# A change to a kernel

A Trainium2 kernel in raw Bass. Each change is traced through the code before it is run; then its result is given, and at the end why.

## The inputs

The reference program's inputs, by name, type and shape:

~~~text
L0_attn_x: float32 [1, 4096, 256]
L0_attn_in_proj_w: float32 [256, 512]
L0_attn_in_proj_b: float32 [512]
L0_attn_conv_w: float32 [256, 1, 3]
L0_attn_conv_b: float32 [256]
L0_attn_logit_a: float32 [256]
L0_attn_ssm_b: float32 [256]
L0_attn_ssm_c: float32 [256]
L0_attn_ssm_d: float32 [256]
L0_attn_out_proj_w: float32 [256, 256]
L0_attn_out_proj_b: float32 [256]
L0_attn_ln_w: float32 [256]
L0_attn_ln_b: float32 [256]
L0_ffn_W1: float32 [256, 1024]
L0_ffn_b1: float32 [1024]
L0_ffn_W2: float32 [1024, 256]
L0_ffn_b2: float32 [256]
L1_attn_w_qkv: float32 [768, 256]
L1_attn_w_out: float32 [256, 256]
L1_attn_b_out: float32 [256]
L1_ffn_slot_query: float32 [1, 16, 256]
L1_ffn_d_Wq: float32 [256, 256]
L1_ffn_d_Wk: float32 [256, 256]
L1_ffn_d_Wv: float32 [256, 256]
L1_ffn_d_Wo: float32 [256, 256]
L1_ffn_d_bq: float32 [256]
L1_ffn_d_bk: float32 [256]
L1_ffn_d_bv: float32 [256]
L1_ffn_d_bo: float32 [256]
L1_ffn_c_Wq: float32 [256, 256]
L1_ffn_c_Wk: float32 [256, 256]
L1_ffn_c_Wv: float32 [256, 256]
L1_ffn_c_Wo: float32 [256, 256]
L1_ffn_c_bq: float32 [256]
L1_ffn_c_bk: float32 [256]
L1_ffn_c_bv: float32 [256]
L1_ffn_c_bo: float32 [256]
L1_ffn_e_ln_g: float32 [16, 256]
L1_ffn_e_ln_b: float32 [16, 256]
L1_ffn_e_W1: float32 [16, 256, 1024]
L1_ffn_e_b1: float32 [16, 1024]
L1_ffn_e_Wg: float32 [16, 256, 1024]
L1_ffn_e_bg: float32 [16, 1024]
L1_ffn_e_W2: float32 [16, 1024, 256]
L1_ffn_e_b2: float32 [16, 256]
~~~

## The kernel

This version passes the check below. Parts that the changes do not touch are left out, as marked.

~~~python
import numpy as np
import concourse.bass as bass
from concourse import mybir
from contextlib import ExitStack
f32 = mybir.dt.float32
bf16 = mybir.dt.bfloat16
ALU = mybir.AluOpType
ACT = mybir.ActivationFunctionType
AX = mybir.AxisListType
ds = bass.ds
P = 128
T = 4096
D = 256
KD = D // P
TILES = T // P
CH = 512
NCH = T // CH
TPC = CH // P
F = 1024
KF = F // P
H = 16
HD = D // H
E = 16
PAIRS = H * E
# ... lines 25 to 31 stand in the diff
Q_PART = (0, 0, 0, 1, 1, 2)
K_PART = (0, 1, 2, 0, 1, 0)
QK_ROWS = TERMS * HD
ROWS = QK_ROWS + SPLITS
HALF = T // 2
# ... lines 37 to 46 left out
class Steps:
    def __init__(self, engine, sem, base=0):
        self.engine, self.sem, self.at = engine, sem, base
    def add(self, instruction):
        instruction.then_inc(self.sem, 1)
        self.at = self.at + 1
    def wait(self):
        self.engine.wait_ge(self.sem, self.at)
    def wait_alone(self):
        self.wait()
        self.engine.sem_inc(self.sem, 1)
        self.at = self.at + 1
def constants():
    half = HD // 2
    inv = (1.0 / np.float32(10000.0) ** (np.arange(0, HD, 2, dtype=np.float32) / np.float32(HD))).astype(np.float32)
    ang = (np.arange(T, dtype=np.float32)[:, None] * inv[None, :]).astype(np.float32)
    cos, sin = np.cos(ang).astype(np.float32), np.sin(ang).astype(np.float32)
    rope = np.zeros((P, 2, T), np.float32)
# ... lines 65 to 68 left out
    e = np.arange(P)
    head_of = (np.arange(KD)[None, :, None] * P + e[:, None, None]) // HD
    mask = (head_of == np.arange(H)[None, None, :]).astype(np.float32)
    slot = (e[:, None] % E == np.arange(E)[None, :]).astype(np.float32)
    pick = np.zeros((P, GROUPS, 4), np.float32)
# ... lines 74 to 76 left out
    return {"c_rope": rope, "c_ident": np.eye(P, dtype=np.float32), "c_mask": mask, "c_slot": slot, "c_pick": pick}
def build(nc, A, out, stop=99):
    with ExitStack() as ctx:
        program(nc, A, out, ctx, stop)
def program(nc, A, out, ctx, stop):
    taken = set()
    def sb(name, shape, dt=f32, stack=ctx):
        name += "_again" * (name in taken)
        taken.add(name)
        return stack.enter_context(nc.sbuf_tensor(name, shape, dt))
    sems = {}
    def sem(name):
        if name not in sems:
            sems[name] = ctx.enter_context(nc.semaphore(name))
        return sems[name]
# ... lines 92 to 98 left out
    ident = sb("ident", [P, P])
    identb = sb("identb", [P, P], bf16)
    mask = sb("mask", [P, KD, H])
    slotsel = sb("slotsel", [P, E])
    pick = sb("pick", [P, GROUPS, 4])
    ones = sb("ones", [1, P])
    zeros = sb("zeros", [P, D])
    SLOT_W = ("d_Wq", "d_WkT", "d_Wv", "d_Wo", "c_WqT", "c_Wk", "c_Wv", "c_Wo")
    dW = {n: sb(n, [P, KD, D]) for n in SLOT_W}
    cols = sb("cols", [P, 6, KD])
    rows16 = sb("rows16", [E, 5, D])
    eb = sb("eb", [P, 2, GROUPS, KF, 4])
    bo_half = sb("bo_half", [P, D])
    pool_q = sb("pool_q", [P, KD, PAIRS])
    pool_c = sb("pool_c", [P, 2])
    ps = ctx.enter_context(nc.psum_tensor("ps", [P, 8, CH], f32))
    front = [0, 0]
    def norm_tiles(dst, chunk, src=None, m=None, r=None):
        src, m, r = src or X, m or mv, r or rstd
        for t in range(TPC):
            k = chunk * TPC + t
            last = nc.vector.tensor_scalar(dst[:, t:t + 1, :], src[:, ds(k, 1), :], m[:, ds(k, 1), 0:1],
                                           r[:, ds(k, 1)], ALU.subtract, ALU.mult)
        return last
    def transposes(nchunk):
        for k in range(KD):
            for t in range(TPC):
                last = nc.tensor.transpose(ps[:, k, t * P:(t + 1) * P], nchunk[:, t, k * P:(k + 1) * P], ident[:, :])
        return last
    def stats(dve, steps, chunk, src=None, m=None):
# ... lines 129 to 137 left out
        steps.wait()
        steps.add(nc.vector.tensor_scalar(m[:, ds(chunk * TPC, TPC), :], mv4[:, :, :], 1.0, None, ALU.mult))
# ... lines 140 to 145 left out
    def ffn(inst, W):
# ... lines 147 to 149 left out
        w1, w2, b1, b2h, nbuf, nT, hT = (W[k] for k in ("w1", "w2", "b1", "b2h", "nbuf", "nT", "hT"))
        Hb, mvH, rH, lnw, lnb = (W[k] for k in ("Hb", "mvH", "rH", "lnw", "lnb"))
        with nc.Block() as block:
            if inst == 0:
                @block.sync
                def _(sp):
                    xv = A["x"].rearrange("a (n p) d -> (a p) n d", p=P)
# ... lines 157 to 159 left out
                    sp.dma_start(ident[:, :], A["c_ident"]).then_inc(sem("ident_loaded"), 16)
                    sp.dma_start(w1[:, :, :], A["W1"].rearrange("(k p) f -> p k f", p=P)).then_inc(sem("w1_loaded"), 16)
                    load_x(1)
                    sp.dma_start(b1[:, :], A["b1"]).then_inc(sem("b_loaded"), 16)
                    sp.dma_start(b2h[:, :], A["b2"].partition_broadcast(P)).then_inc(sem("b_loaded"), 16)
                    sp.dma_start(w2[:, :, :], A["W2"].rearrange("(k p) f -> p k f", p=P)).then_inc(sem("w2_loaded"), 16)
                    for n in range(2, NCH):
                        load_x(n)
                    later = [(W["win"], A["in_proj_w"].rearrange("(k p) f -> p k f", p=P)),
                             (W["wo"], A["out_proj_w"].rearrange("(k p) f -> p k f", p=P)),
                             (W["c0"], A["ssm_cols"]), (W["ob"], A["out_proj_b"].partition_broadcast(P)),
                             (W["lnw"], A["ln_w"].partition_broadcast(P)), (W["lnb"], A["ln_b"].partition_broadcast(P)),
                             (mask, A["c_mask"]), (slotsel, A["c_slot"]), (pick, A["c_pick"]), (cols, A["cols"]),
                             (rows16, A["rows16"]), (eb, A["eb"]), (bo_half, A["c_bo"].partition_broadcast(P)),
                             ]
                    later += [(dW[n], A[n].rearrange("(k p) f -> p k f", p=P)) for n in SLOT_W]
# ... lines 176 to 254 left out
            def _(dve):
# ... lines 256 to 265 left out
                if inst == 0:
# ... lines 267 to 270 left out
                    s.wait()
                    dve.sem_inc(sem("const_ready"), 1)
                    for n in range(2):
                        dve.wait_ge(sem(f"x_loaded{n}"), 16)
                        stats(dve, s, n)
                        s.wait()
                        dve.sem_inc(sem("chunk_stats"), 1)
                else:
# ... lines 279 to 283 left out
                    for n in range(2):
                        dve.wait_ge(sem("fin_done"), n + 1)
                        stats(dve, s, n)
                        s.wait()
# ... lines 288 to 294 left out
                def turned(n, par):
                    dve.wait_ge(sem("transposed"), base + n + 1)
                    nc.vector.tensor_copy(nT[:, par, :, :], ps[:, 0:2, :]).then_inc(sem("nT_ready"), 1)
                def chunk(n, par):
# ... lines 299 to 307 left out
                    steps.wait()
# ... lines 309 to 311 left out
                    steps.wait()
                    nc.vector.scalar_tensor_tensor(xc, ps[:, 6:8, :].rearrange("p b (t d) -> p (b t) d", d=D),
                                                   0.5, xc, ALU.mult, ALU.add).then_inc(sem("x_updated"), 1)
# ... lines 315 to 321 left out
                if inst == 0:
# ... lines 323 to 328 left out
                    s.wait()
# ... lines 330 to 332 left out
    def scan_layer(W):
# ... lines 334 to 336 left out
        nbuf, nT, win, wo, c0, ob = (W[k] for k in ("nbuf", "nT", "win", "wo", "c0", "ob"))
        uT, Hb, mvH = (W[k] for k in ("uT", "Hb", "mvH"))
        BU, BV, W0, W1, W2, CB, LOGIT, SB, SC, SD = range(10)
        with ExitStack() as s2:
# ... lines 341 to 350 left out
            with nc.Block() as block:
                @block.scalar
                def _(act):
# ... lines 354 to 356 left out
                    def turned(n, par):
                        act.wait_ge(sem("transposed"), base + n + 1)
                        nc.scalar.activation(nT[:, par, :, :], ps[:, 0:2, :], ACT.Copy).then_inc(sem("nT_ready"), 1)
# ... lines 360 to 450 left out
                def _(dve):
# ... lines 452 to 456 left out
                    s.wait()
# ... lines 458 to 463 left out
                    s.wait()
# ... lines 465 to 469 left out
                    def convolve(n, par):
# ... lines 471 to 475 left out
                        steps.wait()
# ... lines 477 to 479 left out
                    def scan(n, par):
                        dve.wait_ge(sem("bv_ready"), n + 1)
                        dve.wait_ge(sem("y_done"), n + 1)
                        for k in range(KD):
                            steps.add(nc.vector.tensor_tensor_scan(hs[:, par, k, :], decays[:, k, :], bv[par][:, k, :],
                                                                   hs[:, 1 - par, k, CH - 1:CH], ALU.mult, ALU.add))
                        steps.wait()
                        dve.wait_ge(sem("dv_ready"), n + 1)
                        for k in range(KD):
                            i = nc.vector.scalar_tensor_tensor(vT[:, k, ds(n * CH, CH)], hs[:, par, k, :], col(SC, k), dv[par][:, k, :],
                                                               ALU.mult, ALU.add)
# ... lines 491 to 511 left out
                    def gate(n, par):
                        dve.wait_ge(sem("gate_ready"), n + 1)
                        chunk = n % NCH
                        nc.vector.tensor_tensor(oT[:, par, :, :], cols_of(chunk), uT[:, ds(chunk, 1), :, :].rearrange("p a k c -> p (a k) c"),
                                                ALU.mult).then_inc(sem("gated"), 1)
                    def residual(n, par):
                        norm_tiles(rn[:, par], n % NCH).then_inc(sem("rn_ready"), 1)
                    def output(n, par):
# ... lines 520 to 527 left out
                        gsteps.wait()
# ... lines 529 to 536 left out
    def slots(inst):
        n8 = inst * NCH
        first = inst == 0
        with ExitStack() as s3:
            ring = sb("ring", [P, RING, 4 * F], stack=s3)
            nbuf = sb("s_nbuf", [P, 2, TPC, D], stack=s3)
            nT = sb("s_nT", [P, 2, KD, CH], stack=s3)
            zs = sb("zs", [P, KD, PAIRS], stack=s3)
            rsum = sb("rsum", [P, 2], stack=s3)
            pool_pairs(inst, n8, first, ring, nbuf, nT, zs, rsum)
            xq = sb("xq", [P, KD, PAIRS], stack=s3)
            xb = sb("xb", [1, PAIRS], stack=s3)
            xm = sb("xm", [P, KD, D], stack=s3)
            experts(inst, ring, zs, rsum, xq, xb, xm)
            cross(inst, n8, nbuf, nT, xq, xb, xm)
    def unit_loads(sp, inst, units):
        for u in units:
            g, kind, half = u // 6, u // 2 % 3, u % 2
            use = inst * 4 * 6 + u
            if use >= RING:
                sp.wait_ge(sem("unit_used"), use - RING + 1)
            dst = ring_of[0][:, u % RING, :]
            if kind < 2:
                src = A[("e_W1", "e_Wg")[kind]].rearrange("(j g) (k p) f -> g k p j f", g=GROUPS, p=P)[g, half]
                sp.dma_start(dst.rearrange("p (j f) -> p j f", j=4), src).then_inc(sem(f"unit_loaded{u % RING}"), 16)
            else:
                src = A["e_W2"].rearrange("(j g) (h p c) d -> g h p j (c d)", g=GROUPS, h=2, c=4)[g, half]
                sp.dma_start(dst.rearrange("p (j f) -> p j f", j=4), src).then_inc(sem(f"unit_loaded{u % RING}"), 16)
    ring_of = [None]
    def pool_pairs(inst, n8, first, ring, nbuf, nT, zs, rsum):
        ring_of[0] = ring
        base, nbase = front
        front[0] += NCH + 1
# ... lines 570 to 584 stand in the diff
                    unit_loads(sp, inst, range(RING))
                @block.scalar
                def _(act):
                    root()
                    act.preload_act_table(ACT.Exp)
                    def turned(n, par):
                        act.wait_ge(sem("transposed"), base + n + 1)
                        nc.scalar.activation(nT[:, par, :, :], ps[:, 0:2, :], ACT.Copy).then_inc(sem("nT_ready"), 1)
                    def chunk(n, par):
                        turned(n + 1, 1 - par)
                        act.wait_ge(sem("pool_scored"), n8 + n + 1)
                        nc.scalar.activation(scores[:, :, ds(n * CH, CH)], ps[:, 2 + 2 * par:4 + 2 * par, :],
                                             ACT.Copy).then_inc(sem("scores_saved"), 1)
                    turned(0, 0)
                    with act.Fori(0, NCH // 2) as i:
# ... lines 600 to 608 stand in the diff
                    weigh(0, 0)
                    with act.Fori(0, NCH // 2) as i:
                        weigh(2 * i + 1, 1)
                        weigh(2 * i + 2, 0)
                @block.tensor
                def _(pe):
                    if first:
                        for k in range(KD):
                            i = nc.tensor.transpose(ps[:, 7, k * E:(k + 1) * E], rows16[:, 0, k * P:(k + 1) * P], ident[0:E, 0:E])
                        i.then_inc(sem("fold_pe"), 1)
                        pe.wait_ge(sem("fold_dve"), 1)
                        for c in range(KD):
                            for k in range(KD):
                                i = nc.tensor.matmul(ps[:, 6, c * E:(c + 1) * E], dW["d_Wq"][:, k, c * P:(c + 1) * P],
# ... lines 623 to 625 left out
                        for c in range(KD):
                            for k in range(KD):
                                i = nc.tensor.matmul(ps[:, 7, c * PAIRS:(c + 1) * PAIRS], dW["d_WkT"][:, k, c * P:(c + 1) * P],
                                                     qb[:, k, :], start=(k == 0), stop=(k == KD - 1))
                        for c in range(2):
                            for k in range(KD):
                                i = nc.tensor.matmul(ps[:, 6, c:c + 1], qb[:, k, c * P:(c + 1) * P], cols[:, 1, k:k + 1],
# ... lines 633 to 639 left out
                    def chunk(n, par):
# ... lines 641 to 643 left out
                        for c in range(2):
                            for k in range(KD):
                                i = nc.tensor.matmul(ps[:, 2 + 2 * par + c, :], pool_q[:, k, c * P:(c + 1) * P],
                                                     nT[:, par, k, :], start=(k == 0), stop=(k == KD - 1))
                        i.then_inc(sem("pool_scored"), 1)
                    turn(0, 0)
                    with pe.Fori(0, NCH // 2) as i:
                        chunk(2 * i, 0)
                        chunk(2 * i + 1, 1)
                    def turn_probs(n, par):
                        pe.wait_ge(sem("weighed"), inst * (NCH + 1) + n + 1)
# ... lines 655 to 661 stand in the diff
                        pe.wait_ge(sem("normed"), nbase + NCH + 2 + n + 1)
                        for t in range(TPC):
                            for c in range(KD):
                                i = nc.tensor.matmul(ps[:, 6 + c, 0:PAIRS], nbuf[:, par, t, c * P:(c + 1) * P], probT[:, par, t, :],
                                                     start=False, stop=False)
                        i.then_inc(sem("pooled"), 1)
                    for c in range(KD):
                        nc.tensor.matmul(ps[:, 6 + c, 0:PAIRS], ident[:, :], zeros[:, :], start=True, stop=False)
# ... lines 670 to 675 left out
                    for c in range(KD):
                        i = nc.tensor.matmul(ps[:, 6 + c, 0:PAIRS], ident[:, :], zeros[:, :], start=False, stop=True)
                    i.then_inc(sem("pool_summed"), 1)
                @block.vector
                def _(dve):
                    s = Steps(dve, sem("pool_start"), inst * 5)
                    if first:
                        f = Steps(dve, sem("fold_step"))
                        dve.wait_ge(sem("fold_pe"), 1)
                        nc.vector.tensor_copy(sqT[:, :, :], ps[:, 7, 0:KD * E].rearrange("p (k e) -> p k e", k=KD)).then_inc(sem("fold_dve"), 1)
                        dve.wait_ge(sem("fold_pe"), 2)
                        for k in range(KD):
                            f.add(nc.vector.tensor_scalar(sqT[:, k, :], ps[:, 6, k * E:(k + 1) * E], cols[:, 0, k:k + 1], None, ALU.add))
                        f.wait()
                        for k in range(KD):
                            i = nc.vector.tensor_tensor(qb[:, k, :].rearrange("p (h s) -> p h s", h=H),
                                                        sqT[:, k, None, :].to_broadcast([P, H, E]),
                                                        mask[:, k, :, None].to_broadcast([P, H, E]), ALU.mult)
# ... lines 694 to 701 left out
                    def chunk(n, par):
# ... lines 703 to 705 left out
                        nc.vector.tensor_reduce(mx8[:, :, ds(n, 1)], scores[:, :, ds(n * CH, CH)], AX.X, ALU.max).then_inc(sem("chunk_max"), 1)
# ... lines 707 to 711 left out
                    s.wait()
                    s.add(nc.vector.tensor_tensor(mx[:, :], mx[:, :], pool_c[:, :], ALU.add))
                    s.wait()
                    s.add(nc.vector.tensor_tensor(nb[:, :], pool_c[:, :], mx[:, :], ALU.subtract))
                    s.wait()
                    nc.vector.tensor_scalar(nb[:, :], nb[:, :], SCALE, None, ALU.mult).then_inc(sem("shift_ready"), 1)
                    dve.wait_ge(sem("transposed"), base + NCH + 1)
                    norm_tiles(nbuf[:, 0], 0).then_inc(sem("normed"), 1)
                    def evacuate(n, par):
                        dve.wait_ge(sem("prob_turned"), inst * (NCH + 1) + n + 1)
                        nc.vector.tensor_copy(probT[:, par, :, :], ps[:, 2 + 2 * par:4 + 2 * par, :].rearrange("p b (t e) -> p (b t) e", e=PAIRS)).then_inc(sem("probT_ready"), 1)
# ... lines 723 to 732 left out
                    s.wait()
                    s.add(nc.vector.reciprocal(rsum[:, :], ssum[:, :]))
                    dve.wait_ge(sem("pool_summed"), inst + 1)
                    nc.vector.tensor_copy(zs[:, :, :], ps[:, 6:8, 0:PAIRS])
    def experts(inst, ring, zs, rsum, xq, xb, xm):
        W = dW
        with ExitStack() as s5:
            rm = sb("rm", [P, 2, D], stack=s5)
            aT = sb("aT", [P, KD, E], stack=s5)
            o16 = sb("o16", [E, D], stack=s5)
            h16 = sb("h16", [E, D], stack=s5)
            s16 = sb("s16", [E, 6], stack=s5)
            m16 = sb("m16", [E, 2], stack=s5)
            r16 = sb("r16", [E, 1], stack=s5)
            hT = sb("e_hT", [P, KD, 32], stack=s5)
            ug = sb("ug", [P, 2, F], stack=s5)
            ua = sb("ua", [P, 2, KF, 4], stack=s5)
            ac = sb("ac", [P, KF, 4], stack=s5)
            ys = sb("ys", [P, F], stack=s5)
            y16 = sb("y16", [E, D], stack=s5)
            oT = sb("e_oT", [P, KD, E], stack=s5)
            kv = sb("kv", [P, 2, KD, E], stack=s5)
            kb = sb("kb", [P, 2, KD, PAIRS], stack=s5)
            a0, p0, v0, g0 = inst * 2, inst * 6, inst * 9, inst * GROUPS
            with nc.Block() as block:
                @block.sync
                def _(sp):
                    unit_loads(sp, inst, range(RING, UNITS))
                    sp.wait_ge(sem("y_rows"), inst + 1)
                    sp.dma_start(y16[:, :], ys[0:P:32, :].rearrange("j (g d) -> j g d", g=GROUPS)).then_inc(sem("y_loaded"), 16)
                @block.scalar
                def _(act):
                    act.wait_ge(sem("o_var"), inst + 1)
                    nc.scalar.activation(r16[:, :], m16[:, 1:2], ACT.Sqrt, bias=eps[0:E, :]).then_inc(sem("o_root"), 1)
                    act.preload_act_table(ACT.Silu)
# ... lines 768 to 774 left out
                def _(pe):
# ... lines 776 to 780 left out
                    pe.wait_ge(sem("slot_dve"), v0 + 1)
                    for c in range(KD):
                        for k in range(2):
                            i = nc.tensor.matmul(ps[:, 1, c * E:(c + 1) * E], rm[:, k, c * P:(c + 1) * P], slotsel[:, :],
                                                 start=(k == 0), stop=(k == 1))
                    i.then_inc(sem("slot_pe"), 1)
                    pe.wait_ge(sem("slot_dve"), v0 + 2)
                    for k in range(KD):
                        i = nc.tensor.matmul(ps[0:E, 2, 0:D], aT[:, k, :], W["d_Wo"][:, k, :], start=(k == 0), stop=(k == KD - 1))
                    i.then_inc(sem("slot_pe"), 1)
                    pe.wait_ge(sem("slot_dve"), v0 + 3)
                    for k in range(KD):
                        i = nc.tensor.transpose(ps[:, 7, k * E:(k + 1) * E], h16[:, k * P:(k + 1) * P], ident[0:E, 0:E])
                    i.then_inc(sem("slot_pe"), 1)
                    pe.wait_ge(sem("slot_dve"), v0 + 4)
                    u = 0
                    def arrived():
                        before = inst * ((UNITS - u % RING + RING - 1) // RING)
                        pe.wait_ge(sem(f"unit_loaded{u % RING}"), 16 * (before + u // RING + 1))
                    for g in range(GROUPS):
                        for m in range(2):
                            if g or inst:
                                pe.wait_ge(sem(("u_saved", "g_saved")[m]), g0 + g)
                            for k in range(KD):
                                arrived()
                                for b in range(2):
                                    for j in range(4):
                                        i = nc.tensor.matmul(ps[32 * j:32 * j + 32, 2 * m + b, :], hT[:, k, :],
                                                             ring[:, u % RING, j * F + b * CH:j * F + (b + 1) * CH],
# ... lines 810 to 818 left out
                        for m in range(2):
                            for f in range(KF):
                                at = (f // 4) * CH + f % 4
# ... lines 822 to 825 left out
                        for half in range(2):
                            arrived()
                            for c in range(4):
                                for j in range(4):
                                    i = nc.tensor.matmul(ps[32 * j:32 * j + 1, 5 + g // 2, (g % 2) * D:(g % 2 + 1) * D],
                                                         ac[:, 4 * half + c, j:j + 1],
                                                         ring[:, u % RING, j * F + c * D:j * F + (c + 1) * D],
# ... lines 833 to 835 left out
                    pe.wait_ge(sem("slot_dve"), v0 + 5)
                    for k in range(KD):
                        i = nc.tensor.transpose(ps[:, 7, k * E:(k + 1) * E], o16[:, k * P:(k + 1) * P], ident[0:E, 0:E])
                    i.then_inc(sem("slot_pe"), 1)
                    pe.wait_ge(sem("slot_dve"), v0 + 6)
                    for m, name in enumerate(("c_Wk", "c_Wv")):
                        for c in range(KD):
                            for k in range(KD):
                                i = nc.tensor.matmul(ps[:, 0, (m * KD + c) * E:(m * KD + c + 1) * E], W[name][:, k, c * P:(c + 1) * P],
                                                     oT[:, k, :], start=(k == 0), stop=(k == KD - 1))
                    i.then_inc(sem("slot_pe"), 1)
                    pe.wait_ge(sem("slot_dve"), v0 + 8)
                    for c in range(KD):
                        for k in range(KD):
                            nc.tensor.matmul(ps[:, 1, c * PAIRS:(c + 1) * PAIRS], W["c_WqT"][:, k, c * P:(c + 1) * P],
                                             kb[:, 0, k, :], start=(k == 0), stop=(k == KD - 1))
                    for k in range(KD):
                        nc.tensor.matmul(ps[0:1, 2, 0:PAIRS], cols[:, 3, k:k + 1], kb[:, 0, k, :], start=(k == 0), stop=(k == KD - 1))
# ... lines 854 to 859 left out
                def _(dve):
                    s = Steps(dve, sem("slot_step"), inst * 7)
                    dve.wait_ge(sem("slot_pe"), p0 + 1)
                    for c in range(2):
                        i = nc.vector.scalar_tensor_tensor(rm[:, c, :].rearrange("p (h d) -> p h d", h=H),
                                                           ps[:, 0, c * D:(c + 1) * D].rearrange("p (h d) -> p h d", h=H),
                                                           rsum[:, c:c + 1], mask[:, c, :, None].to_broadcast([P, H, HD]),
                                                           ALU.mult, ALU.mult)
                    i.then_inc(sem("slot_dve"), 1)
                    dve.wait_ge(sem("slot_pe"), p0 + 2)
                    for k in range(KD):
                        i = nc.vector.tensor_scalar(aT[:, k, :], ps[:, 1, k * E:(k + 1) * E], cols[:, 2, k:k + 1], None, ALU.add)
                    i.then_inc(sem("slot_dve"), 1)
                    dve.wait_ge(sem("slot_pe"), p0 + 3)
                    s.add(nc.vector.tensor_tensor(o16[:, :], ps[0:E, 2, 0:D], rows16[:, 1, :], ALU.add))
                    s.wait()
                    s.add(nc.vector.tensor_tensor(o16[:, :], o16[:, :], rows16[:, 0, :], ALU.add))
                    s.wait()
                    s.add(nc.vector.bn_stats(s16[:, :], o16[:, :]))
                    s.wait()
                    nc.vector.bn_aggr(m16[:, :], s16[:, :]).then_inc(sem("o_var"), 1)
                    dve.wait_ge(sem("o_root"), inst + 1)
                    s.add(nc.vector.reciprocal(r16[:, :], r16[:, :]))
                    s.wait()
                    s.add(nc.vector.tensor_scalar(h16[:, :], o16[:, :], m16[:, 0:1], r16[:, :], ALU.subtract, ALU.mult))
                    s.wait()
                    s.add(nc.vector.tensor_tensor(h16[:, :], h16[:, :], rows16[:, 2, :], ALU.mult))
                    s.wait()
                    nc.vector.tensor_tensor(h16[:, :], h16[:, :], rows16[:, 3, :], ALU.add).then_inc(sem("slot_dve"), 1)
                    dve.wait_ge(sem("slot_pe"), p0 + 4)
                    hp = ps[:, 7, 0:KD * E].rearrange("p (k e) -> p k e", k=KD)
                    nc.vector.tensor_copy(hT[:, :, 0:E], hp)
                    nc.vector.tensor_copy(hT[:, :, E:2 * E], hp).then_inc(sem("slot_dve"), 1)
                    for g in range(GROUPS):
                        dve.wait_ge(sem("u_up"), g0 + g + 1)
                        dve.wait_ge(sem("picked"), g0 + g)
                        nc.vector.tensor_copy(ug[:, 0, :], ps[:, 0:2, :].rearrange("p b c -> p (b c)")).then_inc(sem("u_saved"), 1)
                        dve.wait_ge(sem("picked"), g0 + g + 1)
                        nc.vector.tensor_tensor(ua[:, :, :, :].rearrange("p m f j -> p m (f j)"),
                                                ps[:, 4, 0:2 * KF * 4].rearrange("p (m x) -> p m x", m=2),
                                                eb[:, :, g, :, :].rearrange("p m f j -> p m (f j)"), ALU.add).then_inc(sem("biased"), 1)
                        dve.wait_ge(sem("silu_done"), g0 + g + 1)
                        nc.vector.tensor_tensor(ac[:, :, :], ua[:, 0, :, :], ua[:, 1, :, :], ALU.mult).then_inc(sem("gated16"), 1)
                    dve.wait_ge(sem("unit_used"), (inst + 1) * UNITS)
                    for j in range(4):
                        i = nc.vector.tensor_copy(ys[32 * j:32 * j + 1, :], ps[32 * j:32 * j + 1, 5:7, :].rearrange("p b c -> p (b c)"))
                    i.then_inc(sem("y_rows"), 1)
                    s.add(nc.vector.tensor_tensor(o16[:, :], o16[:, :], rows16[:, 4, :], ALU.add))
                    s.wait()
                    dve.wait_ge(sem("y_loaded"), 16 * (inst + 1))
                    nc.vector.tensor_tensor(o16[:, :], o16[:, :], y16[:, :], ALU.add).then_inc(sem("slot_dve"), 1)
                    dve.wait_ge(sem("slot_pe"), p0 + 5)
                    nc.vector.tensor_copy(oT[:, :, :], hp).then_inc(sem("slot_dve"), 1)
                    dve.wait_ge(sem("slot_pe"), p0 + 6)
                    for m in range(2):
                        for k in range(KD):
                            i = nc.vector.tensor_scalar(kv[:, m, k, :], ps[:, 0, (m * KD + k) * E:(m * KD + k + 1) * E],
                                                        cols[:, 4 + m, k:k + 1], None, ALU.add)
                    i.then_inc(sem("slot_dve"), 1)
                    dve.wait_ge(sem("slot_dve"), v0 + 7)
                    for m in range(2):
                        for k in range(KD):
                            i = nc.vector.tensor_tensor(kb[:, m, k, :].rearrange("p (h s) -> p h s", h=H),
                                                        kv[:, m, k, None, :].to_broadcast([P, H, E]),
                                                        mask[:, k, :, None].to_broadcast([P, H, E]), ALU.mult)
                    i.then_inc(sem("slot_dve"), 1)
                    dve.wait_ge(sem("folded"), inst + 1)
                    nc.vector.tensor_copy(xq[:, :, :], ps[:, 1, :].rearrange("p (k e) -> p k e", k=KD))
                    nc.vector.tensor_copy(xb[:, :], ps[0:1, 2, 0:PAIRS])
                    nc.vector.tensor_copy(xm[:, :, :], ps[:, 3, :].rearrange("p (k e) -> p k e", k=KD)).then_inc(sem("slot_dve"), 1)
    def cross(inst, n8, nbuf, nT, xq, xb, xm):
# ... lines 931 to 933 left out
        with ExitStack() as s6:
            pr = sb("pr", [P, 2, TPC, H, E], stack=s6)
# ... lines 936 to 939 left out
            sbank = ps[:, 2:4, :].rearrange("p b (t s) -> p (b t) s", s=E)
# ... lines 941 to 948 left out
            with nc.Block() as block:
# ... lines 950 to 965 left out
                def _(act):
                    act.preload_act_table(ACT.Exp)
                    def turned(n, par):
                        act.wait_ge(sem("transposed"), base + n + 1)
                        nc.scalar.activation(nT[:, par, :, :], ps[:, 0:2, :], ACT.Copy).then_inc(sem("nT_ready"), 1)
                    def weigh(n, par):
                        act.wait_ge(sem("x_shifted"), n8 + n + 1)
                        nc.scalar.activation(pr[:, par], pr[:, par], ACT.Exp, scale=SCALE).then_inc(sem("x_exp"), 1)
# ... lines 974 to 987 left out
                def _(pe):
# ... lines 989 to 992 left out
                    def score(n, par):
                        pe.wait_ge(sem("nT_ready"), base + n + 1)
                        pe.wait_ge(sem("x_shifted"), n8 + n)
                        for t in range(TPC):
                            o = ps[:, 2 + t // 2, (t % 2) * PAIRS:(t % 2 + 1) * PAIRS]
# ... lines 998 to 1027 left out
                def _(dve):
                    if inst == 0:
                        nc.vector.tensor_scalar(bo_half[:, :], bo_half[:, :], 0.5, None, ALU.mult).then_inc(sem("bo_step"), 1)
# ... lines 1031 to 1034 left out
                    def shift(n, par):
# ... lines 1036 to 1039 left out
                        nc.vector.tensor_tensor(flat[par], sbank, mxh[:, :, None].to_broadcast([P, TPC * H, E]), ALU.subtract).then_inc(sem("x_shifted"), 1)
                    def update(n):
# ... lines 1042 to 1044 left out
                        nc.vector.scalar_tensor_tensor(xc, ps[:, 6:8, :].rearrange("p b (t d) -> p (b t) d", d=D),
                                                       0.5, xc, ALU.mult, ALU.add).then_inc(sem("xx_updated"), 1)
# ... lines 1047 to 1050 left out
                    def step(n, par, tail):
# ... lines 1052 to 1058 left out
                        sums.wait()
                        sums.add(nc.vector.reciprocal(smh[:, :], smh[:, :]))
                        sums.wait()
                        nc.vector.tensor_tensor(flat[par], flat[par], smh[:, :, None].to_broadcast([P, TPC * H, E]), ALU.mult).then_inc(sem("pr_ready"), 1)
# ... lines 1063 to 1086 left out
    def project(wout, bout, V, parts):
# ... lines 1088 to 1090 left out
        with ExitStack() as s8:
            wqkv = sb("wqkv", [P, KD, 5 * D], stack=s8)
            nbuf = sb("p_nbuf", [P, 2, TPC, D], stack=s8)
            nT = sb("p_nT", [P, 2, KD, CH], stack=s8)
# ... lines 1095 to 1099 left out
            with nc.Block() as block:
                @block.sync
                def _(sp):
# ... lines 1103 to 1106 left out
                    def chunk(n, par):
                        sp.wait_ge(sem("rotated"), (n - 1) * ITEMS) if not isinstance(n, int) or n > 1 else None
                        sp.dma_start(rope[:, par, :, :], A["c_rope"][:, :, ds(n * CH, CH)]).then_inc(sem(f"rope_loaded{par}"), 16)
# ... lines 1110 to 1126 left out
                def _(act):
                    root()
                    def turned(n, par):
                        act.wait_ge(sem("transposed"), base + n + 1)
                        nc.scalar.activation(nT[:, par, :, :], ps[:, 0:2, :], ACT.Copy).then_inc(sem("nT_ready"), 1)
# ... lines 1132 to 1189 left out
                def _(dve):
# ... lines 1191 to 1194 left out
                    def chunk(n, par):
# ... lines 1196 to 1199 left out
                        for m in range(ITEMS):
# ... lines 1201 to 1205 left out
                            nc.vector.scalar_tensor_tensor(tb[:, m, :], ps[:, 3 + 2 * b, :], scale, rope[:, par, 1, :],
                                                           ALU.mult, ALU.mult).then_inc(sem("banks_read"), 1)
                            steps.wait()
# ... lines 1209 to 1213 left out
    def attend(V, O, parts):
# ... lines 1215 to 1218 left out
        with ExitStack() as s9:
# ... lines 1220 to 1235 left out
            with nc.Block() as block:
# ... lines 1237 to 1267 left out
                def _(act):
# ... lines 1269 to 1274 left out
                    with act.Fori(0, ROUNDS) as it:
                        for kt in range(KT):
                            act.wait_ge(sem("av_done"), it * KT + kt + 1)
                            for j in range(4):
                                act.wait_ge(sem("score_done"), 4 * KT * it + 4 * kt + j + 1)
                                nc.scalar.activation(pb[:, (4 * kt + j) % PRING, :], ps[:, SC + j, :], ACT.Exp).then_inc(sem("exp_done"), 1)
# ... lines 1281 to 1284 left out
                def _(pool):
                    s = Steps(pool, sem("v_init"))
                    for b in range(3):
                        s.add(nc.gpsimd.memset(kop[QK_ROWS:ROWS, b, :], 1.0))
                        s.wait()
                    s.add(nc.gpsimd.memset(pb[:, PRING // 2:PRING, :], 1.0))
                    s.add(nc.gpsimd.memset(vst[:, :, :], 0.0))
                    s.wait()
                    s.add(nc.gpsimd.memset(vst[:, :, HD:HD + 1], 1.0))
                    s.wait()
# ... lines 1295 to 1380 left out
                def _(dve):
# ... lines 1382 to 1387 left out
                    def split_maxima(part, slots=0):
                        steps.wait()
                        if part == 0:
                            dve.wait_ge(sem("slot_used"), slots + MRING)
                            steps.add(nc.vector.tensor_reduce(mq[:, :], mp[:, :, :], AX.X, ALU.max))
                            steps.wait()
# ... lines 1394 to 1407 left out
                    def outputs(slot0, k, t, it):
# ... lines 1409 to 1412 left out
                        steps.wait()
                        nc.vector.tensor_tensor(O[:, ds(it, 1), t:t + 2, :, :].rearrange("p a t j d -> p (a t) j d"), o[:, :, :, 0:HD],
                                                r[:, :, :, None].to_broadcast([P, 2, 4, HD]), ALU.mult).then_inc(sem("slot_used"), 1)
# ... lines 1416 to 1440 left out
    def project_out(wout, bout, O):
# ... lines 1442 to 1444 left out
        with ExitStack() as s10:
            nbuf = sb("o_nbuf", [P, 2, TPC, D], stack=s10)
            nT = sb("o_nT", [P, 2, KD, CH], stack=s10)
            Oh = O[:, 1:ROUNDS + 1, :, :, :].rearrange("p (h a) t j d -> p a h t j d", a=2)
            with nc.Block() as block:
# ... lines 1450 to 1455 left out
                def _(act):
                    def turned(n, par):
                        act.wait_ge(sem("transposed"), base + n + 1)
                        nc.scalar.activation(nT[:, par, :, :], ps[:, 0:2, :], ACT.Copy).then_inc(sem("nT_ready"), 1)
# ... lines 1460 to 1464 left out
                def _(pe):
# ... lines 1466 to 1469 left out
                    def chunk(n, par):
# ... lines 1471 to 1473 left out
                        for t in range(TPC):
                            for k in range(KD):
                                i = nc.tensor.matmul(ps[:, 6 + t // 2, (t % 2) * D:(t % 2 + 1) * D],
                                                     nT[:, par, k, t * P:(t + 1) * P], wout[:, k, :], start=(k == 0), stop=(k == KD - 1))
# ... lines 1478 to 1506 left out
    with ExitStack() as s1:
        W = {"w1": sb("w1", [P, KD, F], stack=s1), "w2": sb("w2", [P, KF, D], stack=s1), "b1": sb("b1", [P, KF], stack=s1),
# ... lines 1509 to 1511 left out
             "nbuf": sb("nbuf", [P, 2, TPC, D], stack=s1), "nT": sb("nT", [P, 2, KD, CH], stack=s1),
             "hT": sb("hT", [P, KF, CH], stack=s1),
             "uT": sb("uT", [P, NCH, KD, CH], stack=s1), "mvH": sb("mvH", [P, TILES, 2], stack=s1), "rH": sb("rH", [P, TILES], stack=s1)}
# ... lines 1515 to 1532 left out
def layout(i):
    g = {k: np.asarray(v) for k, v in i.items()}
    col = lambda v: np.ascontiguousarray(v.reshape(-1, P).T)
# ... lines 1536 to 1540 left out
    a["ssm_cols"] = np.stack([col(v) for v in (b[:D], b[D:], cw[:, 0, 0], cw[:, 0, 1], cw[:, 0, 2], g["L0_attn_conv_b"],
                                               g["L0_attn_logit_a"], g["L0_attn_ssm_b"], g["L0_attn_ssm_c"],
                                               g["L0_attn_ssm_d"], b[:D], b[:D])], axis=1)
    s = "L1_ffn_"
    for n in ("d_Wq", "d_Wv", "d_Wo", "c_Wk", "c_Wv", "c_Wo"):
        a[n] = g[s + n]
    a["d_WkT"], a["c_WqT"] = g[s + "d_Wk"].T, g[s + "c_Wq"].T
    a["cols"] = np.stack([col(g[s + n]) for n in ("d_bq", "d_bk", "d_bv", "c_bq", "c_bk", "c_bv")], axis=1)
    rep = lambda v: np.broadcast_to(v, (E, D))
    a["rows16"] = np.stack([g[s + "slot_query"][0], rep(g[s + "d_bo"]), g[s + "e_ln_g"], g[s + "e_ln_b"], g[s + "e_b2"]], axis=1)
    a["eb"] = np.stack([g[s + n].reshape(4, GROUPS, 2, P, 4).transpose(3, 1, 2, 4, 0).reshape(P, GROUPS, KF, 4)
                        for n in ("e_b1", "e_bg")], axis=1)
    a["c_bo"] = g[s + "c_bo"]
    for n in ("e_W1", "e_Wg", "e_W2"):
        a[n] = g[s + n]
    w = g["L1_attn_w_qkv"]
    swap = lambda m: m.reshape(H, 2, HD // 2, D)[:, ::-1].reshape(D, D)
    a["wqkv"] = np.concatenate([w, swap(w[:D]), swap(w[D:2 * D])], axis=0).T
    a["woutT"] = g["L1_attn_w_out"].T
    a["b_out"] = g["L1_attn_b_out"]
    return {k: np.ascontiguousarray(v) for k, v in {**a, **constants()}.items()}
def kernel(**inputs):
# ... lines 1563 to 1566 left out
    A = {n: nc.dram_tensor("in_" + n, a.shape, mybir.dt.from_np(a.dtype), kind="ExternalInput").ap() for n, a in arrays.items()}
    out = nc.dram_tensor("out_x", (1, T, D), f32, kind="ExternalOutput").ap()
    build(nc, A, out)
    r = _run(nc, [{"in_" + n: a for n, a in arrays.items()}], core_ids=[0])
    return r.results[0]["out_x"]
~~~

## The check

Each version is built for the chip and then run in the instruction-level simulator with its race detector on. The run must end, and the outputs must be finite and agree with the reference within bounds. A version can fail by a data race, a semaphore race, a deadlock, NaN or inf, wrong values, a read of memory that it has not written, or a refusal by the build. The simulator fills memory that was never written with NaN and refuses most reads of bytes that still belong to an earlier tile.

## Change 1, to the kernel above

~~~diff
--- before.py
+++ after.py
@@ -25,7 +25,7 @@
 EPS = 1e-5
 SCALE = HD ** -0.5
 GROUPS = 4
-RING = 4
+RING = 6
 UNITS = 6 * GROUPS
 SPLITS = 3
 TERMS = 6
@@ -570,15 +570,14 @@
         front[1] += 2 * NCH + 3
         with ExitStack() as s4:
             scores = sb("scores", [P, 2, T], stack=s4)
-            prob = sb("prob", [P, 2, 2, CH], stack=s4)
-            probT = sb("probT", [P, 2, TPC, PAIRS], stack=s4)
+            probT = nT[:, :, :, :].rearrange("p a k (t e) -> p a (k t) e", e=PAIRS)
             mx8 = sb("mx8", [P, 2, NCH], stack=s4)
             mx = sb("mx", [P, 2], stack=s4)
             nb = sb("nb", [P, 2], stack=s4)
             sums = sb("sums", [P, 2, NCH], stack=s4)
             ssum = sb("ssum", [P, 2], stack=s4)
             sqT = sb("sqT", [P, KD, E], stack=s4)
-            qb = prob[:, 0, :, 0:PAIRS]
+            qb = scores[:, :, 0:PAIRS]
             with nc.Block() as block:
                 @block.sync
                 def _(sp):
@@ -600,9 +599,8 @@
                         chunk(2 * i, 0)
                         chunk(2 * i + 1, 1)
                     def weigh(n, par):
-                        act.wait_ge(sem("prob_turned"), inst * (NCH + 1) + n)
                         for c in range(2):
-                            i = nc.scalar.activation(prob[:, par, c, :], scores[:, c, ds((n % NCH) * CH, CH)], ACT.Exp,
+                            i = nc.scalar.activation(scores[:, c, ds((n % NCH) * CH, CH)], scores[:, c, ds((n % NCH) * CH, CH)], ACT.Exp,
                                                      bias=nb[:, c:c + 1], scale=SCALE, accum_out=sums[:, c, ds(n % NCH, 1)])
                         i.then_inc(sem("weighed"), 1)
                     act.wait_ge(sem("shift_ready"), inst + 1)
@@ -655,7 +653,7 @@
                         for t in range(TPC):
                             for c in range(2):
                                 i = nc.tensor.transpose(ps[:, 2 + 2 * par + t // 2, (t % 2) * PAIRS + c * P:(t % 2) * PAIRS + (c + 1) * P],
-                                                        prob[:, par, c, t * P:(t + 1) * P], ident[:, :])
+                                                        scores[:, c, ds((n % NCH) * CH + t * P, P)], ident[:, :])
                         i.then_inc(sem("prob_turned"), 1)
                     def pool(n, par):
                         pe.wait_ge(sem("probT_ready"), inst * (NCH + 1) + n + 1)
~~~

### Trace

1. Hunks in order.
 - `RING` goes 4 to 6: `ring` becomes [128, 6, 4096] f32, and `unit_loaded{u % RING}` now names six semaphores.
 - `prob` goes. `probT` becomes a view of `nT`. `qb` becomes `scores[:, :, 0:PAIRS]`.
 - `weigh` loses its wait on `prob_turned` and writes its exponentials back into `scores`.
 - `turn_probs` transposes from `scores` at `(n % NCH) * CH + t * P`.

2. Ring counts. Do 24 units fit six slots in both instances? Each slot serves 24/6 = 4 units. `before = inst * ((UNITS - u % RING + RING - 1) // RING)` gives 29//6 = 4 for slot 0 and 24//6 = 4 for slot 5. For inst 0, u=6 waits `unit_used` >= 1 and u=23 waits >= 18. For inst 1, u=0 has use 24 and waits >= 19; u=5 waits >= 24. The arithmetic closes, although the `unit_used` increments are left out.

3. Space in `pool_pairs`, bytes per partition.
 - Printed globals from `ident` to `pool_c`: 28216.
 - If X is 32 tiles of D it takes 32768, and mv plus rstd 384: 61368.
 - `ring` 98304, `nbuf` 8192, `nT` 8192, `zs` 2048, `rsum` 8: 178112.
 - `scores` 32768 and the small tiles 280: 211160.
 The Trainium skill's SBUF page gives about 208 KiB usable, 212992 bytes. About 1.8 KB remains for left-out allocations and padding. Experts adds 5120 for xq, xb and xm and roughly 23 KB of its own without `scores`, so it is smaller. Some of cross is left out. No printed line forces a refusal.

4. `qb` over `scores`. Shape is [P, 2, 256], as its users need. DVE writes it before the fold matmuls read it. The first chunk writer is ACT, after `act.wait_ge(sem("pool_scored"), n8 + n + 1)`. That increment comes from a later PE matmul, and matmuls complete in program order. The old contents are dead by then.

5. `probT` over `nT`. Splitting CH=512 into t=2, e=256 gives [P, 2, 4, 256], legal for DVE and PE. Does `evacuate(0, 0)` hit a live `nT`? ACT's last write there is `turned(8, 0)` inside `chunk(7, 1)`, ahead of `weigh(0, 0)`. PE transposes only after `weighed`, having already issued the scoring matmuls that read `nT[:, 1]`. DVE then waits on `prob_turned`. The chain covers both halves.

6. The in-place `weigh`, by trips. After `weigh(0, 0)`, the loop has i = 0..3:
 - i=0: n=1 and 2, columns 512:1024 and 1024:1536.
 - i=1: n=3 and 4.
 - i=3: n=7, columns 3584:4096, then n=8. `n % NCH` is 0, so columns 0:512 again.
 There are nine calls for eight chunks; `inst * (NCH + 1)` in the printed waits agrees. The ninth call formerly recomputed chunk 0 from untouched scores into `prob[:, 0]`, giving the same sum.

7. What orders the ninth call against PE? `turn_probs(0, 0)` waits `weighed` >= inst*9 + 1 and reads `scores[:, c, 0:512]`. ACT's `weigh(8, 0)` writes those columns. The removed line `act.wait_ge(sem("prob_turned"), inst * (NCH + 1) + n)` would have required count 8 in inst 0, which covers turn 0. Now ACT waits once, on `shift_ready` >= inst + 1, before all nine calls. `shift_ready` comes from DVE before any probability transpose. No later ACT wait stands in the printed loop, so the PE read and ACT overwrite are unordered. ACT may well run later in time, but no semaphore says so.

8. Values at the ninth call. The input is already p0 = exp(SCALE*s + nb); the output is exp(SCALE*p0 + nb), SCALE being 0.25. `accum_out` replaces `sums[:, c, 0]` with the sum of that. If the left-out `ssum` reduction follows all nine increments, `rsum` is wrong too. This is a second fault, separate from the ordering.

9. Do chunks 1 to 7 suffer? Each is overwritten once, before its own `weighed` increment. PE reads chunk n after count n+1. They close; only the wrap to chunk 0 fails.

10. Weighing. The missing PE-to-ACT edge on `scores` columns 0:512 exists on every schedule, and the race detector should report it in the first pooling phase, before the final outputs are compared. The corrupted sum would be the value-level symptom. The forecast is a data race, with wrong values as the alternative.

Verdict before the run: it fails with a data race (chance of passing: 3 in 100).

### Result

The version was refused by the build.

~~~text
AssertionError: a register-held lhsT / LDWEIGHTS address is not supported with float32 operands
  line 546, in slots: pool_pairs(inst, n8, first, ring, nbuf, nT, zs, rsum)
  line 611, in pool_pairs: @block.tensor
  line 670, in _: turn_probs(2 * i + 1, 1)
  line 655, in turn_probs: i = nc.tensor.transpose(ps[:, 2 + 2 * par + t // 2, (t % 2) * PAIRS + c * P:(t % 2) * PAIRS + (c + 1) * P],
~~~

## Trying a fix

The build refuses a float32 stationary operand whose address sits in a register. Line 655 transposes `scores[:, c, ds((n % NCH) * CH + t * P, P)]`; line 670 calls it with `2 * i + 1`, so the offset follows the loop register. The input of a transpose is its stationary operand. The removed `prob[:, par, c, ...]` had a static address. Steps 7 and 8 also hold: the ninth `weigh` rewrites chunk 0. A repair needs a static, double-buffered `prob` of 8192 bytes per partition, but step 3's 211160 plus 8192 exceeds 212992. Slot 5 of the six-slot ring has 16384 bytes and can serve until pooling ends, if unit 5 loads afterwards. No other printed stationary operand here has a register-held offset.

~~~diff
--- before.py
+++ after.py
@@ -571,4 +571,5 @@
         with ExitStack() as s4:
             scores = sb("scores", [P, 2, T], stack=s4)
+            prob = ring[:, RING - 1, 0:4 * CH].rearrange("p (a c x) -> p a c x", a=2, c=2)
             probT = nT[:, :, :, :].rearrange("p a k (t e) -> p a (k t) e", e=PAIRS)
             mx8 = sb("mx8", [P, 2, NCH], stack=s4)
@@ -582,5 +583,5 @@
                 @block.sync
                 def _(sp):
-                    unit_loads(sp, inst, range(RING))
+                    unit_loads(sp, inst, range(RING - 1))
                 @block.scalar
                 def _(act):
@@ -600,6 +601,7 @@
                         chunk(2 * i + 1, 1)
                     def weigh(n, par):
+                        act.wait_ge(sem("prob_turned"), inst * (NCH + 1) + n)
                         for c in range(2):
-                            i = nc.scalar.activation(scores[:, c, ds((n % NCH) * CH, CH)], scores[:, c, ds((n % NCH) * CH, CH)], ACT.Exp,
+                            i = nc.scalar.activation(prob[:, par, c, :], scores[:, c, ds((n % NCH) * CH, CH)], ACT.Exp,
                                                      bias=nb[:, c:c + 1], scale=SCALE, accum_out=sums[:, c, ds(n % NCH, 1)])
                         i.then_inc(sem("weighed"), 1)
@@ -654,5 +656,5 @@
                             for c in range(2):
                                 i = nc.tensor.transpose(ps[:, 2 + 2 * par + t // 2, (t % 2) * PAIRS + c * P:(t % 2) * PAIRS + (c + 1) * P],
-                                                        scores[:, c, ds((n % NCH) * CH + t * P, P)], ident[:, :])
+                                                        prob[:, par, c, t * P:(t + 1) * P], ident[:, :])
                         i.then_inc(sem("prob_turned"), 1)
                     def pool(n, par):
@@ -756,5 +758,6 @@
                 @block.sync
                 def _(sp):
-                    unit_loads(sp, inst, range(RING, UNITS))
+                    sp.wait_ge(sem("pool_summed"), inst + 1)
+                    unit_loads(sp, inst, range(RING - 1, UNITS))
                     sp.wait_ge(sem("y_rows"), inst + 1)
                     sp.dma_start(y16[:, :], ys[0:P:32, :].rearrange("j (g d) -> j g d", g=GROUPS)).then_inc(sem("y_loaded"), 16)
~~~

The transpose regains a static address, and the ninth `weigh` again reads untouched scores. The restored `prob_turned` wait guards the buffers. Units 0 to 4 load while pooling runs, units 5 to 23 after `pool_summed`, so every slot still gets four units per instance and the counts in `arrived` stand. The view adds no bytes. Left-out tensors in `cross` beside the larger ring could still overflow, and the order of `probT` over `nT` has not been run yet. Both seem modest risks. Chance of passing: 80 in 100.

The patched version passed the check.

The run confirms that a static `prob` in `ring` slot 5 builds and passes; the patched version was not run on a chip. The patch cures the fault, but gives up the in-place `weigh` and unit 5's load during pooling. "needs a static, double-buffered `prob`" is false: `weigh(n)` waits for all n earlier turns, so one half suffices. "exceeds 212992" rests on step 3's guess at X. No run tested the `pool_summed` wait alone.

## Why change 1 failed

The rule that decides the case comes from the message: a float32 stationary operand needs an address fixed when the program is built. A call with the constant `n = 0` meets it even in the changed version, since its column offsets 0, 128, 256 and 384 are constants; the call `turn_probs(2 * i + 1, 1)`, which the message names, does not. Before the change `par`, `c` and `t` were Python integers in every call, and `n` did not enter the operand's address.

On a chip. The build refuses this version, so no program exists and nothing reaches a chip.

The trace in hindsight. Step 7 quoted the transpose's new columns only for the case `n = 0` and asked only about ordering. No step tested whether the new operand was a legal stationary operand for `n` from a loop. Step 5 called operands legal for PE but covered only `probT`. Step 6 ran ACT's loop with numbers, which hid that `n` is a register there, and in the PE loop too. Step 9's finding for chunks 1 to 7 holds for the ordering alone, because the refused call serves chunks 1, 3, 5 and 7. Comparing the removed and the added operand in the diff would have shown the address going from static to register-held.

Step 10 then ranked the race first, although a refusal by the build comes before any race detector.

The race of step 7 and the double exponential of step 8 follow from the printed code, but no run shows them. The patched version has neither: `weigh(8, 0)` writes `prob`, leaves `scores` intact, and waits for `prob_turned` >= 8 in instance 0.

To carry over. When a change alters the stationary operand of a float32 matmul or transpose inside a hardware loop, check whether the start address still consists of Python integers. The build refuses a register-held one, before any race can be reported.
